# A change to a kernel

A Trainium2 kernel in raw Bass. Each change is traced through the code before it is run; then its result is given, and at the end why.

## The inputs

From the reference program:

~~~python
kernel_name = 'mk_seq_preln_d1_jaxref_r8_a20de1'
~~~

The reference program's inputs, by name, type and shape:

~~~text
L0_attn_x: float32 [8, 512, 128]
L0_attn_Wq: float32 [128, 128]
L0_attn_bq: float32 [128]
L0_attn_Wk: float32 [128, 128]
L0_attn_bk: float32 [128]
L0_attn_Wv: float32 [128, 128]
L0_attn_bv: float32 [128]
L0_attn_Wo: float32 [128, 128]
L0_attn_bo: float32 [128]
L0_ffn_Wqkv: float32 [6, 128, 3072]
L0_ffn_q_scale: float32 [6, 64]
L0_ffn_k_scale: float32 [6, 64]
L0_ffn_Wo: float32 [6, 1024, 128]
L0_ffn_ln_g: float32 [6, 128]
L0_ffn_ln_b: float32 [6, 128]
L0_ffn_W1: float32 [6, 128, 682]
L0_ffn_b1: float32 [6, 682]
L0_ffn_W2: float32 [6, 341, 128]
L0_ffn_b2: float32 [6, 128]
~~~

## The kernel

This version passes the check below. Parts that the changes do not touch are left out, as marked.

~~~python
from contextlib import ExitStack
import numpy as np
import concourse.bass as bass
from concourse import mybir
F32 = mybir.dt.float32
BF16 = mybir.dt.bfloat16
F32R = mybir.dt.float32r
ACT = mybir.ActivationFunctionType
ALU = mybir.AluOpType
AX = mybir.AxisListType.X
P = 128
NSEQ, SEQ, DIM = 8, 512, 128
TOK = NSEQ * SEQ
HEADS = 16
EPS = 1e-5
HD1, PADH = 8, 32
GROUPS = HEADS * PADH // P
HPG = P // PADH
QB = SEQ // P
UNITS = GROUPS * QB * HPG
SETS = UNITS // HPG
UNIT_LIST = [(g, b, i) for g in range(GROUPS) for b in range(QB) for i in range(HPG)]
TR_LAG, PV_LAG = 4, 6
N_PROBS = 8
WO_AT, RES_LN_AT, X_LN_AT, Q_AT, K_AT, V_AT, DIAG_AT = 8, 11, 17, 24, 27, 30, 42
V_STEP = 3
DEPTH, HD, WIN = 6, 64, 32
INNER = HEADS * HD
PAIRS = HEADS // 2
HALF_HD = HD // 2
QHEADS = P // HALF_HD
QUADS = HEADS // QHEADS
TOKS = SEQ // 2
STEPS = 2 * QUADS
BLK = 2 * WIN
KEYS = BLK + WIN
NBLK = SEQ // BLK
NB = TOKS // BLK
QK_SCALE = 8.0
DIM_INNER = int(DIM * 4 * 2 / 3)
CHUNKS = [(c, min(P, DIM_INNER - c)) for c in range(0, DIM_INNER, P)]
NC = len(CHUNKS)
MASKED = 1e30
def wait(eng, sem, value):
    if not (isinstance(value, int) and value <= 0):
        eng.wait_ge(sem, value)
def build_stage1(nc, d, res_sb, u_sb):
    with ExitStack() as st:
        def sb(name, shape, dt=F32):
            return st.enter_context(nc.sbuf_tensor(name, shape, dt))
        def sem(name):
            return st.enter_context(nc.semaphore(name))
        bank = [st.enter_context(nc.psum_tensor(f"s1_bank{i}", [P, 512], F32)) for i in range(8)]
        proj_bank, y_bank, tr_bank, score_bank = bank[0], bank[1], bank[2:4], bank[4:8]
# ... lines 55 to 87 left out
        S = {n: sem("s1_" + n) for n in names}
# ... lines 89 to 93 left out
        block = st.enter_context(nc.Block())
        def seq_of(t, s):
            return t[:, bass.ds(s * SEQ, SEQ)]
        def sequences(eng, prepare, unit, finish):
            def units(s, par, first=False, last=False):
                for t in range(UNITS):
                    unit(s, par, t, first, last)
# ... lines 101 to 109 left out
        def behind(s, par, t, lag, first):
            u = t - lag
            if u >= UNITS or (u < 0 and first):
                return None
            return (s, par, u) if u >= 0 else (s - 1, 1 - par, UNITS + u)
        def on_vector(u):
            return u % HPG == 0
        def pt(u):
            return S["pt_vector"] if on_vector(u) else S["pt_scalar"]
        def pt_count(s, u):
            if on_vector(u):
                return s * SETS + (u // HPG + 1)
            return s * (SETS * (HPG - 1)) + (u // HPG * (HPG - 1) + u % HPG)
        @block.sync
        def _(sp):
            for dst, src in loads:
                sp.dma_start(dst, src).then_inc(S["loaded"], 16)
        @block.gpsimd
        def _(pool):
            pool.memset(mean_w[:, :], 1.0 / DIM).then_inc(S["const_ready"], 1)
            pool.memset(eps[:, :], EPS).then_inc(S["const_ready"], 1)
            def normalise(s, u):
                n = P * (UNIT_LIST[u][1] + 1)
                pool.wait_ge(S["rden_done"], s * UNITS + (u + 1))
                row = probs[:, u % N_PROBS, 0:n]
                nc.gpsimd.tensor_tensor(row, row, rden[:, u:u + 1].to_broadcast([P, n]), ALU.mult)\
                  .then_inc(S["probs_done"], 1)
            with pool.Fori(0, NSEQ) as s:
                for u in range(UNITS):
                    normalise(s, u)
        def copy_out(eng_wait, copy, s, u, first):
            nb, of_set = UNIT_LIST[u][1] + 1, u // HPG
            eng_wait(S["tr_done"], s * UNITS + (u + 1))
            if not (first and of_set < 2):
                eng_wait(S["pv_done"], s * SETS + (of_set - 1))
            return copy(probs_t[:, of_set % 2, u % HPG, 0:nb, :].rearrange("p b q -> p (b q)"),
                        tr_bank[u % 2][:, 0:nb * P])
        @block.scalar
        def _(act):
            act.wait_ge(S["const_ready"], 2)
            def square(k):
                act.wait_ge(S["ln_xc"], k + 1)
                nc.scalar.activation(sq[:, :], xc[:, :], ACT.Square).then_inc(S["ln_sq"], 1)
            def inverse_std(k):
                act.wait_ge(S["ln_var"], k + 1)
                nc.scalar.activation(rstd[:, :], proj_bank[:, :], ACT.Ln, bias=eps[:, 0:1]).then_inc(S["ln_log"], 1)
                act.wait_ge(S["ln_log"], k + 1)
                nc.scalar.activation(rstd[:, :], rstd[:, :], ACT.Exp, scale=-0.5).then_inc(S["ln_rstd"], 1)
            def keys(s, par):
                act.wait_ge(S["proj_done"], s * (2 + QB) + 2)
                nc.scalar.activation(k_t[:, par, :], proj_bank[:, :], ACT.Identity, bias=bk[:, 0:1])\
                  .then_inc(S["k_ready"], 1)
            def prepare(s, par, k):
                act.wait_ge(S["loaded"], n_loaded)
                act.preload_act_table_set("natural_log_exp_and_others")
                square(k)
                inverse_std(k)
                keys(s, par)
            def finish(s, k):
                square(k)
                inverse_std(k)
            def unit(s, par, t, first, last):
                if t == 0:
                    act.preload_act_table_set("natural_log_exp_and_others")
                if t < UNITS:
                    n = P * (UNIT_LIST[t][1] + 1)
                    act.wait_ge(S["max_done"], s * UNITS + (t + 1))
                    if not (first and t < N_PROBS):
                        act.wait_ge(S["tr_done"], s * UNITS + (t - N_PROBS + 1))
                    nc.scalar.activation(probs[:, t % N_PROBS, 0:n], score_bank[t % 4][:, 0:n], ACT.Exp, scale=-1.0,
                                         bias=neg_max[:, t:t + 1], accum_out=den[:, t:t + 1]).then_inc(S["exp_done"], 1)
                of = behind(s, par, t, TR_LAG, first)
                if of and not on_vector(of[2]):
                    copy_out(act.wait_ge, lambda o, i: nc.scalar.activation(o, i, ACT.Copy), of[0], of[2], first)\
                        .then_inc(S["pt_scalar"], 1)
                of = behind(s, par, t, PV_LAG + 1, first)
                if of and (of[2] + 1) % (QB * HPG) == 0:
                    g = of[2] // (QB * HPG)
                    act.wait_ge(S["pv_done"], of[0] * SETS + (of[2] + 1) // HPG)
                    if g == 0 and not first:
                        act.wait_ge(S["wo_done"], of[0])
                    nc.scalar.activation(y_t[:, g, :], y_bank[:, :], ACT.Copy).then_inc(S["y_ready"], 1)
                if t < UNITS and not first:
                    if t == RES_LN_AT + 1:
                        square(2 * s)
                    if t == RES_LN_AT + 4:
                        inverse_std(2 * s)
                if t < UNITS and not last:
                    if t == X_LN_AT + 1:
                        square(2 * s + 1)
                    if t == X_LN_AT + 4:
                        inverse_std(2 * s + 1)
                    if t == K_AT + 1:
                        keys(s + 1, 1 - par)
            sequences(act, prepare, unit, finish)
        @block.vector
        def _(dve):
            dve.wait_ge(S["loaded"], n_loaded)
            nc.vector.tensor_copy(ident_b[:, :], ident[:, :]).then_inc(S["mask_ready"], 1)
            nc.vector.tensor_copy(causal_b[:, :], causal[:, :]).then_inc(S["mask_ready"], 1)
            def centre(k, src):
                wait(dve, S["ln_xn"], k)
                dve.wait_ge(S["ln_mean"], k + 1)
                nc.vector.tensor_tensor(xc[:, :], src, proj_bank[:, :], ALU.subtract).then_inc(S["ln_xc"], 1)
            def divide(k, dst):
                dve.wait_ge(S["ln_rstd"], k + 1)
                nc.vector.tensor_tensor(dst, xc[:, :], rstd[:, :], ALU.mult).then_inc(S["ln_xn"], 1)
            def queries(s):
                dve.wait_ge(S["proj_done"], s * (2 + QB) + 1)
                nc.vector.tensor_scalar(q_t[:, :], proj_bank[:, :], bq[:, 0:1], -float(HD1) ** -0.5, ALU.add, ALU.mult)\
                  .then_inc(S["q_ready"], 1)
            def values(s, par, b):
                dve.wait_ge(S["proj_done"], s * (2 + QB) + (2 + b + 1))
                nc.vector.tensor_tensor(v[:, par, b, :], proj_bank[:, :], bv[:, :], ALU.add).then_inc(S["v_ready"], 1)
            def diag(s, par, h):
                dve.wait_ge(S["q_ready"], s + 1)
                nc.vector.tensor_scalar(q_diag[:, par, h, :], q_t[:, :], own_rows[:, h:h + 1], None, ALU.mult)\
                  .then_inc(S["diag_done"], 1)
            def residual(s):
                dve.wait_ge(S["wo_done"], s + 1)
                nc.vector.scalar_tensor_tensor(seq_of(res_sb, s), proj_bank[:, :], bo[:, 0:1], seq_of(x_sb, s),
                                               ALU.add, ALU.add).then_inc(S["res_done"], 1)
            def prepare(s, par, k):
                centre(k, seq_of(x_sb, s))
                divide(k, xn[:, :])
                queries(s)
                for b in range(QB):
                    values(s, par, b)
                for h in range(HEADS):
                    diag(s, par, h)
            def finish(s, k):
                residual(s)
                dve.wait_ge(S["res_done"], s + 1)
                centre(k, seq_of(res_sb, s))
                divide(k, seq_of(u_sb, s))
# ... lines 245 to 279 left out
        def _(pe):
# ... lines 281 to 283 left out
            def mean(src):
                nc.tensor.matmul(proj_bank[:, :], mean_w[:, :], src, start=True, stop=True).then_inc(S["ln_mean"], 1)
            def var(k):
                pe.wait_ge(S["ln_sq"], k + 1)
                nc.tensor.matmul(proj_bank[:, :], mean_w[:, :], sq[:, :], start=True, stop=True).then_inc(S["ln_var"], 1)
            def project(w, ready, count):
                pe.wait_ge(ready, count)
                nc.tensor.matmul(proj_bank[:, :], w[:, :], xn[:, :], start=True, stop=True).then_inc(S["proj_done"], 1)
            def values(s, b):
                if b == 0:
                    pe.wait_ge(S["k_ready"], s + 1)
                else:
                    pe.wait_ge(S["v_ready"], s * QB + b)
                nc.tensor.matmul(proj_bank[:, :], xn[:, b * P:(b + 1) * P], wv[:, :], start=True, stop=True)\
                  .then_inc(S["proj_done"], 1)
            def output(s):
                pe.wait_ge(S["y_ready"], s * GROUPS + GROUPS)
                for g in range(GROUPS):
                    last = nc.tensor.matmul(proj_bank[:, :], wo[:, g, :], y_t[:, g, :],
                                            start=(g == 0), stop=(g == GROUPS - 1))
                last.then_inc(S["wo_done"], 1)
            def prepare(s, par, k):
                mean(seq_of(x_sb, s))
                var(k)
                project(wq, S["ln_xn"], k + 1)
                project(wk, S["q_ready"], s + 1)
                for b in range(QB):
                    values(s, b)
            def finish(s, k):
                output(s)
                pe.wait_ge(S["res_done"], s + 1)
                mean(seq_of(res_sb, s))
                var(k)
                pe.wait_ge(S["ln_xn"], k + 1)
            def unit(s, par, t, first, last):
# ... lines 319 to 321 left out
                if t < UNITS:
# ... lines 323 to 328 left out
                    nc.tensor.matmul(score_bank[t % 4][:, n - P:n], ident_b[:, :], causal_b[:, :],
                                     start=False, stop=True, skip_group_check=True).then_inc(S["score_done"], 1)
                of = behind(s, par, t, TR_LAG, first)
                if of:
# ... lines 333 to 361 left out
                if t < UNITS and not first:
                    if t == WO_AT:
                        output(s - 1)
                    if t == RES_LN_AT:
                        pe.wait_ge(S["res_done"], s)
                        mean(seq_of(res_sb, s - 1))
                    if t == RES_LN_AT + 3:
                        var(2 * s)
                if t < UNITS and not last:
                    if t == X_LN_AT:
                        if first:
                            pe.wait_ge(S["v_ready"], QB)
                        else:
                            pe.wait_ge(S["ln_log"], 2 * s + 1)
                        mean(seq_of(x_sb, s + 1))
                    if t == X_LN_AT + 3:
                        var(2 * s + 1)
# ... lines 379 to 385 left out
V_UNITS = [(half, j) for half in range(2) for j in range(NBLK)]
V_PER_STEP = len(V_UNITS) // STEPS
LAG_MIX, LAG_NORM, LAG_SCORE, LAG_VALUE = 1, 2, 3, 4
WO_STEP = LAG_VALUE
LN_STEP = WO_STEP + 1
POOL_Q = [(head, head // 2) for head in range(1, QHEADS)]
VECTOR_Q = [(0, 0)] + [(head, 1 - head // 2) for head in range(QHEADS)]
LN_SCALE = 2.0 ** 16
NORM_FLOOR = 1e-24
def build_stage2(nc, d, res_sb, u_sb, out, depth):
    with ExitStack() as st:
        def sb(name, shape, dt=F32):
            return st.enter_context(nc.sbuf_tensor(name, shape, dt))
        def sem(name):
            return st.enter_context(nc.semaphore(name))
        proj_ps = st.enter_context(nc.psum_tensor("s2_proj", [P, 2, 2, TOKS], F32))
        bank = [st.enter_context(nc.psum_tensor(f"s2_bank{i}", [P, 512], F32)) for i in range(2, 8)]
        ss_bank, score_bank, v_bank, y_bank = bank[0], bank[1:3], bank[3:5], bank[5]
        up_bank = [tuple(proj_ps[:, i, :, :].rearrange("p a t -> p (a t)") for i in range(2)),
                   (score_bank[0][:, :], score_bank[1][:, :]), (v_bank[0][:, :], v_bank[1][:, :])]
        w_high = sb("s2_w_high", [P, QUADS * 4 * P + INNER], F32R)
        w_rest = sb("s2_w_rest", [P, QUADS * 4 * P + INNER], F32R)
        wqk = [w[:, 0:QUADS * 4 * P].rearrange("p (a b n) -> p a b n", a=QUADS, b=4) for w in (w_high, w_rest)]
        wv = [w[:, QUADS * 4 * P:] for w in (w_high, w_rest)]
        wo = sb("s2_wo", [P, PAIRS, DIM])
        qk_scale = sb("s2_qk_scale", [P, 4])
        w1 = sb("s2_w1", [P, 2 * DIM_INNER])
        w2 = sb("s2_w2", [P, NC, DIM])
        vec = sb("s2_vec", [P, 2 + 2 * NC + 1])
        ln_g, ln_b, b2 = vec[:, 0:1], vec[:, 1:2], vec[:, 2 + 2 * NC:3 + 2 * NC]
        rot_cos = sb("s2_cos", [P, 2, 2, SEQ])
        rot_sin = sb("s2_sin", [P, 2, 2, SEQ])
# ... lines 418 to 444 left out
        xa = sb("s2_xa", [P, TOK])
        v_flat = v[:, :, :, :].rearrange("p a b n -> p (a b n)")
        gate = [v_flat[:, c * SEQ:(c + 1) * SEQ] for c in range(NC)]
        hid = [[v_flat[:, c * SEQ:(c + 1) * SEQ] for c in range((par + 1) * NC, (par + 2) * NC)] for par in range(2)]
# ... lines 449 to 453 left out
        S = {n: sem("s2_" + n) for n in names}
        N_ATTN_DMA, N_FFN_DMA = 6, 3
        NQP = len(POOL_Q)
        block = st.enter_context(nc.Block())
        def seq_of(t, s):
            return t[:, bass.ds(s * SEQ, SEQ)]
        def steps(eng, l, body):
            for p in range(STEPS):
                body(l, 0, p, True)
            with eng.Fori(1, NSEQ) as s:
                for p in range(STEPS):
                    body(l, s, p, False)
            for p in range(WO_STEP + 1):
                body(l, NSEQ, p, False)
        def live(s, p, lag, first):
            if first:
                return p >= lag
            return p < lag if isinstance(s, int) else True
        def step_no(l, s, p):
            return l * (NSEQ * STEPS) + s * STEPS + p
        def place(p, lag):
            m = (p - lag) % STEPS
            return m // 2, m % 2, m % 2
        @block.sync
        def _(sp):
            sp.dma_start(ident[:, :], d["c_ident"]).then_inc(S["const_in"], 16)
            sp.dma_start(by_sin[:, :, :, :].rearrange("p a b t -> p (a b t)")[:, 0:2 * NB * KEYS], d["c_band"])\
              .then_inc(S["const_in"], 16)
            sp.dma_start(same_head[:, :], d["c_same_head"]).then_inc(S["const_in"], 16)
            sp.wait_ge(S["zeroed"], 3)
            def layer(l, first):
                def of_layer(name):
                    a = d[name]
                    return (a[0:1] if first else a[bass.ds(l, 1)]).rearrange("o p n -> (o p) n")
                if not first:
                    sp.wait_ge(S["attn_res"], l * NSEQ)
                for dst, src in ((w_raw[:, 0:QUADS * 4 * P], of_layer("f_wqk")),
                                 (w_raw[:, QUADS * 4 * P:], of_layer("f_wv")),
                                 (wo[:, :, :].rearrange("p a n -> p (a n)"), of_layer("f_wo")),
                                 (qk_scale[:, :], of_layer("f_qk_scale")),
                                 (rot_cos[:, :, 0, :], d["c_cos"]), (rot_sin[:, :, 0, :], d["c_sin"])):
                    sp.dma_start(dst, src).then_inc(S["attn_w"], 16)
                def shifted(s):
                    at = s * SEQ if isinstance(s, int) else sp.snap(s * SEQ)
                    if not isinstance(s, int):
                        sp.wait_ge(S["xs_rest"], l * NSEQ + s)
                    sp.dma_start(xs_raw[0:64, WIN:WIN + SEQ], u_sb[0:64, bass.ds(at, SEQ)]).then_inc(S["xs_in"], 16)
                    sp.dma_start(xs_raw[64:128, WIN + 1:WIN + SEQ], u_sb[64:128, bass.ds(at, SEQ - 1)])\
                      .then_inc(S["xs_in"], 16)
                def shifted_ffn(s):
                    at = s * SEQ if isinstance(s, int) else sp.snap(s * SEQ)
                    sp.wait_ge(S["attn_res"], l * NSEQ + s + 1)
                    sp.dma_start(xf[0:64, :], u_sb[0:64, bass.ds(at, SEQ)]).then_inc(S["xf_in"], 16)
                    sp.dma_start(xf[64:128, 1:SEQ], u_sb[64:128, bass.ds(at, SEQ - 1)]).then_inc(S["xf_in"], 16)
                if not first:
                    sp.wait_ge(S["ffn_res"], (l - 1) * NSEQ + 1)
                shifted(0)
                if not first:
                    sp.wait_ge(S["ffn_res"], l * NSEQ)
                for dst, src in ((w1[:, :], of_layer("f_w1")),
                                 (w2[:, :, :].rearrange("p a n -> p (a n)"), of_layer("f_w2")),
                                 (vec[:, :], of_layer("f_vec"))):
                    sp.dma_start(dst, src).then_inc(S["ffn_w"], 16)
                with sp.Fori(1, NSEQ) as s:
                    shifted(s)
                    shifted_ffn(s - 1)
                shifted_ffn(NSEQ - 1)
            layer(0, True)
            if depth > 1:
                with sp.Fori(1, depth) as l:
                    layer(l, False)
            sp.wait_ge(S["sum_done"], 1)
            sp.dma_start(out, res_sb[:, :]).then_inc(S["stored"], 16)
            sp.wait_ge(S["stored"], 16)
        def write_q(eng, p, head, half):
            par = place(p, LAG_NORM)[2]
            src = slice(HALF_HD * head, HALF_HD * (head + 1))
            row = HD * half + HALF_HD * (head % 2)
            return eng.tensor_tensor(
                q_diag[row:row + HALF_HD, par, head // 2, :, head % 2, :],
                rotated[src, par, 0, half, :].rearrange("p (b q) -> p b q", q=BLK),
                inv_norm[src, par, 0, :].rearrange("p (b q) -> p b q", q=BLK), ALU.mult)
        def write_k(eng, p, pair, half):
            quad, toks, par = place(p, LAG_NORM)
            src, dst = slice(HD * pair, HD * (pair + 1)), slice(HD * half, HD * (half + 1))
            at = WIN + toks * TOKS
            return eng.tensor_tensor(k_t[dst, quad % 2, pair, at:at + TOKS], rotated[src, par, 1, half, :],
                                     inv_norm[src, par, 1, :], ALU.mult)
        def copy_out(eng_wait, copy, n, p, first):
            m = n - LAG_VALUE
            if not (first and p == LAG_VALUE):
                eng_wait(S["pv_done"], m)
            for h in range(2):
                eng_wait(S["tr_done"], 2 * m + (h + 1))
                copy(probs_t[0:KEYS, h, :, :, :].rearrange("p b h q -> p (b h q)"), score_bank[h][0:KEYS, :])\
                    .then_inc(S["pt_done"], 1)
        @block.gpsimd
        def _(pool):
# ... lines 552 to 559 left out
            def step(l, s, p, first):
                n = step_no(l, s, p)
                def rotate(half):
                    par = place(p, LAG_MIX)[2]
                    nc.gpsimd.tensor_tensor(rotated[:, par, :, half, :], rotated[:, par, :, half, :],
                                            by_sin[:, :, 1 - half, :], (ALU.subtract, ALU.add)[half])\
                      .then_inc(S["add_done"], 1)
                def normalise(h, written):
                    m, par = n - LAG_SCORE, place(p, LAG_SCORE)[2]
                    if written is not None:
                        pool.wait_ge(S["qd_done"], written)
                    pool.wait_ge(S["rden_done"], 2 * m + (h + 1))
                    part = probs[:, par, h, :, :]
                    by = rden[:, par, h, :].unsqueeze(2).to_broadcast([P, NB, KEYS])
                    nc.gpsimd.tensor_tensor(part, part, by, ALU.mult).then_inc(S["probs_done"], 1)
                norm, score = live(s, p, LAG_NORM, first), live(s, p, LAG_SCORE, first)
                mix = live(s, p, LAG_MIX, first)
                if p == 0 and live(s, p, 0, first):
                    pool.wait_ge(S["xs_high"], l * NSEQ + s + 1)
                    nc.gpsimd.tensor_tensor(xs_rest[:, :], xs_raw[:, :], xs_high[:, :].bitcast(F32), ALU.subtract)\
                      .then_inc(S["xs_rest"], 1)
                written = NQP * (n - LAG_NORM + 1) if norm else None
                if mix:
                    m = n - LAG_MIX
                    pool.wait_ge(S["sq_done"], m + 1)
                    nc.gpsimd.tensor_tensor(sq[:, :, 0, :], sq[:, :, 0, :], sq[:, :, 1, :], ALU.add)\
                      .then_inc(S["sqadd_done"], 1)
                if norm:
                    m = n - LAG_NORM
                    pool.wait_ge(S["inv_done"], m + 1)
                    pool.wait_ge(S["add_done"], 2 * m + 2)
                    if not (first and p < LAG_NORM + 2):
                        pool.wait_ge(S["score_done"], 2 * m - 2)
                    pool.wait_ge(S["add_done"], 2 * m + 2)
                    if mix:
                        pool.wait_ge(S["sqadd_done"], m + 2)
                    else:
                        pool.wait_ge(S["probs_done"], 2 * (n - LAG_SCORE))
                    for i, (head, half) in enumerate(POOL_Q):
                        if i:
                            pool.wait_ge(S["qd_done"], NQP * m + i)
                        write_q(nc.gpsimd, p, head, half).then_inc(S["qd_done"], 1)
                if score:
                    normalise(0, written)
                    normalise(1, None)
                if mix:
                    if norm and not score:
                        pool.wait_ge(S["qd_done"], written)
                    m = n - LAG_MIX
                    pool.wait_ge(S["prod_done"], 2 * m + 2)
                    rotate(0)
                    rotate(1)
# ... lines 612 to 627 left out
        def _(act):
            act.wait_ge(S["consts"], 4)
            def v_unit(l, s, p, i):
                q = p * V_PER_STEP + i
                half, j = V_UNITS[q]
                act.wait_ge(S["v_mm"], (l * NSEQ + s) * len(V_UNITS) + (q + 1))
                nc.scalar.activation(v[0:KEYS, half, j, :], v_bank[i][0:KEYS, :], ACT.Copy).then_inc(S["v_done"], 1)
            def centred_square(f):
                act.wait_ge(S["f_xc"], f + 1)
                nc.scalar.activation(rstd[:, :], xc[:, :], ACT.Square).then_inc(S["f_sq"], 1)
            def inverse_std(f):
                act.wait_ge(S["f_var"], f + 1)
                nc.scalar.activation(rstd[:, :], ss_bank[:, :], ACT.Ln, bias=eps[:, 0:1]).then_inc(S["f_log"], 1)
                act.wait_ge(S["f_log"], f + 1)
                nc.scalar.activation(rstd[:, :], rstd[:, :], ACT.Exp, scale=-0.5).then_inc(S["f_rstd"], 1)
            def step(l, s, p, first):
                n = step_no(l, s, p)
                full = live(s, p, 0, first)
                if p == 0:
                    act.preload_act_table_set("natural_log_exp_and_others")
                f = l * NSEQ + s - 1
                ln = full and not first
                if live(s, p, LAG_VALUE, first) and p > 0:
                    copy_out(act.wait_ge, lambda o, i: nc.scalar.activation(o, i, ACT.Copy), n, p, first)
                if full and p == 0:
                    act.wait_ge(S["xs_in"], (l * NSEQ + s) * 32 + 32)
                    if not first:
                        act.wait_ge(S["proj_done"], n)
                    nc.scalar.activation(xs_high[:, :], xs_raw[:, :], ACT.Copy).then_inc(S["xs_high"], 1)
                if full and p > 0:
                    v_unit(l, s, p, 0)
                if live(s, p, LAG_NORM, first):
                    m, par = n - LAG_NORM, place(p, LAG_NORM)[2]
                    act.wait_ge(S["guard_done"], m + 1)
                    nc.scalar.activation(inv_norm[:, par, :, :], inv_norm[:, par, :, :], ACT.Ln, scale=LN_SCALE)\
                      .then_inc(S["log_done"], 1)
                    act.wait_ge(S["log_done"], m + 1)
                    nc.scalar.activation(inv_norm[:, par, :, :], inv_norm[:, par, :, :], ACT.Exp, scale=-0.5,
                                         bias=ln_shift[:, 0:1]).then_inc(S["inv_done"], 1)
                if ln and p == LN_STEP + 1:
                    centred_square(f)
                if ln and p == LN_STEP + 2:
                    inverse_std(f)
                if live(s, p, LAG_SCORE, first):
                    m, par = n - LAG_SCORE, place(p, LAG_SCORE)[2]
                    if not (first and p < LAG_SCORE + 2):
                        act.wait_ge(S["tr_done"], 2 * m - 2)
                    for h in range(2):
                        act.wait_ge(S["max_done"], 2 * m + (h + 1))
                        for b in range(NB):
                            last = nc.scalar.activation(probs[:, par, h, b, :],
                                                        score_bank[h][:, b * KEYS:(b + 1) * KEYS], ACT.Exp,
                                                        scale=-1.0, bias=neg_max[:, par, h, b:b + 1],
                                                        accum_out=den[:, par, h, b:b + 1])
                        last.then_inc(S["exp_done"], 1)
                if full and p == 0:
                    v_unit(l, s, p, 0)
                if full:
                    v_unit(l, s, p, 1)
                if full:
                    act.wait_ge(S["proj_done"], n + 1)
                    if not (first and p == 0):
                        act.wait_ge(S["ss_done"], n)
                    nc.scalar.activation(sq[:, :, :, :], proj_ps[:, :, :, :], ACT.Square)\
                      .then_inc(S["sq_done"], 1)
                if live(s, p, LAG_VALUE, first):
                    m = n - LAG_VALUE
                    quad, half, _ = place(p, LAG_VALUE)
                    act.wait_ge(S["pv_done"], m + 1)
                    if p == LAG_VALUE and not first:
                        act.wait_ge(S["wo_done"], l * NSEQ + s)
                    nc.scalar.activation(y_t[:, 2 * quad:2 * quad + 2, half * TOKS:(half + 1) * TOKS],
                                         y_bank[:, :].rearrange("p (a t) -> p a t", a=2), ACT.Copy)\
                      .then_inc(S["y_done"], 1)
            def ffn_gate(f):
                for c, (_, m) in enumerate(CHUNKS):
                    act.wait_ge(S["f_up"], f * NC + (c + 1))
                    nc.scalar.activation(gate[c][0:m, :], up_bank[c][1][0:m, :], ACT.Gelu,
                                         bias=vec[0:m, 2 + NC + c:3 + NC + c]).then_inc(S["f_gate"], 1)
            with act.Fori(0, depth) as l:
                steps(act, l, step)
                f = l * NSEQ + NSEQ - 1
                centred_square(f)
                inverse_std(f)
                act.wait_ge(S["ffn_w"], l * (16 * N_FFN_DMA) + 16 * N_FFN_DMA)
                with act.Fori(0, NSEQ) as s:
                    ffn_gate(l * NSEQ + s)
        @block.vector
        def _(dve):
            dve.wait_ge(S["const_in"], 48)
            nc.vector.tensor_copy(ident_b[:, :], ident[:, :]).then_inc(S["cast"], 1)
            nc.vector.tensor_copy(band_b[:, :, :].rearrange("p a k -> p (a k)"),
                                  by_sin[:, :, :, :].rearrange("p a b t -> p (a b t)")[:, 0:2 * NB * KEYS])\
              .then_inc(S["cast"], 1)
            dve.wait_ge(S["consts"], 4)
            dve.wait_ge(S["cast"], 2)
            def centre(f):
                dve.wait_ge(S["f_mean"], f + 1)
                nc.vector.tensor_tensor(xc[:, :], xf[:, :], ss_bank[:, :], ALU.subtract).then_inc(S["f_xc"], 1)
            def divide(l, s):
                f = l * NSEQ + s
                dve.wait_ge(S["f_rstd"], f + 1)
                nc.vector.tensor_tensor(xc[:, :], xc[:, :], rstd[:, :], ALU.mult).then_inc(S["f_xn"], 1)
                dve.wait_ge(S["ffn_w"], l * (16 * N_FFN_DMA) + 16 * N_FFN_DMA)
                dve.wait_ge(S["f_xn"], f + 1)
                nc.vector.tensor_scalar(seq_of(xa, s), xc[:, :], ln_g, ln_b, ALU.mult, ALU.add).then_inc(S["f_xa"], 1)
            def step(l, s, p, first):
                n = step_no(l, s, p)
                ln = live(s, p, 0, first) and not first
                if ln and p == LN_STEP + 1:
                    centre(l * NSEQ + s - 1)
                norm, score = live(s, p, LAG_NORM, first), live(s, p, LAG_SCORE, first)
                def least(h):
                    m, par = n - LAG_SCORE, place(p, LAG_SCORE)[2]
                    dve.wait_ge(S["score_done"], 2 * m + (h + 1))
                    nc.vector.tensor_reduce(neg_max[:, par, h, :],
                                            score_bank[h][:, 0:NB * KEYS].rearrange("p (b k) -> p b k", k=KEYS),
                                            AX, ALU.min).then_inc(S["max_done"], 1)
                def inverse_sum(h):
                    m, par = n - LAG_SCORE, place(p, LAG_SCORE)[2]
                    dve.wait_ge(S["exp_done"], 2 * m + (h + 1))
                    nc.vector.reciprocal(rden[:, par, h, :], den[:, par, h, :]).then_inc(S["rden_done"], 1)
# ... lines 750 to 785 left out
                if live(s, p, 0, first):
# ... lines 787 to 789 left out
                    if not (first and p < 2):
                        dve.wait_ge(S["norm_done"], n - 1)
                        dve.wait_ge(S["qd_done"], NQP * (n - 1))
                    nc.vector.tensor_tensor(rotated[:, par, :, :, :], proj_ps[:, :, :, :], rot_cos[:, :, :, toks],
                                            ALU.mult).then_inc(S["prod_done"], 1)
                    if not (first and p == 0):
                        dve.wait_ge(S["add_done"], 2 * n)
                    nc.vector.tensor_tensor(by_sin[:, :, :, :], proj_ps[:, :, :, :], rot_sin[:, :, :, toks],
                                            ALU.mult).then_inc(S["prod_done"], 1)
                if not first and p == WO_STEP:
                    r = l * NSEQ + s
                    dve.wait_ge(S["wo_done"], r)
                    nc.vector.tensor_tensor(seq_of(u_sb, s - 1), y_bank[:, :], seq_of(u_sb, s - 1), ALU.add)\
                      .then_inc(S["attn_res"], 1)
                if ln and p == LN_STEP + 2:
                    divide(l, s - 1)
            def ffn_hidden(f, par):
                for c, (_, m) in enumerate(CHUNKS):
                    dve.wait_ge(S["f_gate"], f * NC + (c + 1))
                    nc.vector.scalar_tensor_tensor(hid[par][c][0:m, :], up_bank[c][0][0:m, :], vec[0:m, 2 + c:3 + c],
                                                   gate[c][0:m, :], ALU.add, ALU.mult).then_inc(S["f_hid"], 1)
            def ffn_add(f, s):
                dve.wait_ge(S["f_down"], f + 1)
                nc.vector.scalar_tensor_tensor(seq_of(u_sb, s), y_bank[:, :], b2, seq_of(u_sb, s),
                                               ALU.add, ALU.add).then_inc(S["ffn_res"], 1)
            with dve.Fori(0, depth) as l:
                dve.wait_ge(S["tables"], l * 8 + 8)
                steps(dve, l, step)
                dve.wait_ge(S["ffn_w"], l * (16 * N_FFN_DMA) + 16 * N_FFN_DMA)
                centre(l * NSEQ + NSEQ - 1)
                divide(l, NSEQ - 1)
                ffn_hidden(l * NSEQ, 0)
                ffn_hidden(l * NSEQ + 1, 1)
                ffn_add(l * NSEQ, 0)
                with dve.Fori(1, NSEQ // 2) as s2:
                    for par in range(2):
                        f = l * NSEQ + s2 * 2 + par
                        ffn_hidden(f, par)
                        ffn_add(f - 1, s2 * 2 + par - 1)
                ffn_add(l * NSEQ + NSEQ - 1, NSEQ - 1)
            dve.wait_ge(S["ffn_res"], depth * NSEQ)
            nc.vector.tensor_tensor(res_sb[:, :], res_sb[:, :], u_sb[:, :], ALU.add).then_inc(S["sum_done"], 1)
        @block.tensor
        def _(pe):
            pe.wait_ge(S["const_in"], 48)
            pe.wait_ge(S["consts"], 4)
            pe.wait_ge(S["cast"], 2)
            def v_unit(l, s, p, i, first):
                q = p * V_PER_STEP + i
                half, j = V_UNITS[q]
                if not (first and p == 0):
                    pe.wait_ge(S["v_done"], (l * NSEQ + s) * len(V_UNITS) + (q - V_PER_STEP + 1))
                toks, cols = slice(j * BLK, j * BLK + KEYS), slice(half * (INNER // 2), (half + 1) * (INNER // 2))
                out_ps = v_bank[i][0:KEYS, :]
                nc.tensor.matmul(out_ps, xs_high[:, toks], wv[0][:, cols], start=True, stop=False)
                nc.tensor.matmul(out_ps, xs_high[:, toks], wv[1][:, cols], start=False, stop=False)
                nc.tensor.matmul(out_ps, xs_rest[:, toks], wv[0][:, cols], start=False, stop=True)\
                  .then_inc(S["v_mm"], 1)
            def ffn_mean(f):
                pe.wait_ge(S["xf_in"], f * 32 + 32)
                nc.tensor.matmul(ss_bank[:, :], mean_w[:, :], xf[:, :], start=True, stop=True).then_inc(S["f_mean"], 1)
            def ffn_var(f):
                pe.wait_ge(S["f_sq"], f + 1)
                nc.tensor.matmul(ss_bank[:, :], mean_w[:, :], rstd[:, :], start=True, stop=True)\
                  .then_inc(S["f_var"], 1)
            def step(l, s, p, first):
                n = step_no(l, s, p)
                full = live(s, p, 0, first)
                if full and p > 0:
                    v_unit(l, s, p, 0, first)
                if live(s, p, LAG_SCORE, first):
                    m = n - LAG_SCORE
                    quad, half, par = place(p, LAG_SCORE)
                    pe.wait_ge(S["norm_done"], m + 1)
                    pe.wait_ge(S["qd_done"], NQP * (m + 1))
                    for h in range(2):
                        if not (first and p == LAG_SCORE):
                            pe.wait_ge(S["pt_done"], 2 * m + (h - 1))
                        nc.tensor.matmul(score_bank[h][:, 0:NB * KEYS], ident_b[:, :], band_b[:, half, :],
                                         start=True, stop=False, skip_group_check=True)
                        for b in range(NB):
                            at = half * TOKS + b * BLK
                            last = nc.tensor.matmul(
                                score_bank[h][:, b * KEYS:(b + 1) * KEYS],
                                q_diag[:, par, h, b, :, :].rearrange("p h q -> p (h q)"),
                                k_t[:, quad % 2, h, at:at + KEYS], start=False, stop=(b == NB - 1),
                                skip_group_check=True)
                        last.then_inc(S["score_done"], 1)
                if full and p == 0:
# ... lines 879 to 895 left out
                if full:
                    if not (first and p == 0):
                        pe.wait_ge(S["prod_done"], 2 * n)
                    quad, half, _ = place(p, 0)
                    at = WIN + half * TOKS
                    for i in range(2):
                        for c in range(2):
                            w = [part[:, quad, 2 * i + c, :] for part in wqk]
                            nc.tensor.matmul(proj_ps[:, i, c, :], w[0], xs_high[:, at:at + TOKS], start=True, stop=False)
                            nc.tensor.matmul(proj_ps[:, i, c, :], w[0], xs_rest[:, at:at + TOKS], start=False, stop=False)
                            last = nc.tensor.matmul(proj_ps[:, i, c, :], w[1], xs_high[:, at:at + TOKS],
                                                    start=False, stop=True)
                    last.then_inc(S["proj_done"], 1)
                def values():
                    if live(s, p, LAG_VALUE, first):
                        m = n - LAG_VALUE
                        quad, half, _ = place(p, LAG_VALUE)
                        of = l * NSEQ + s - (1 if p < LAG_VALUE else 0)
                        cols = quad // 2
                        pe.wait_ge(S["pt_done"], 2 * m + 2)
                        pe.wait_ge(S["v_done"], of * len(V_UNITS) + (cols * NBLK + (half + 1) * NB))
                        if p == WO_STEP and not first:
                            pe.wait_ge(S["attn_res"], l * NSEQ + s)
                        elif not (first and p == LAG_VALUE):
                            pe.wait_ge(S["y_done"], m)
                        for pair in range(2):
                            for b in range(NB):
                                for h in range(2):
                                    at = (((quad % 2) * 2 + pair) * 2 + h) * HD
                                    to = pair * TOKS + b * BLK
                                    last = nc.tensor.matmul(
                                        y_bank[HD * h:HD * (h + 1), to:to + BLK],
                                        v[0:KEYS, cols, half * NB + b, at:at + HD],
                                        probs_t[0:KEYS, pair, b, h, :], start=True, stop=True, tile_position=(0, HD * h))
                        last.then_inc(S["pv_done"], 1)
                def transposes():
                    if live(s, p, LAG_SCORE, first):
                        m, par = n - LAG_SCORE, place(p, LAG_SCORE)[2]
                        for h in range(2):
                            pe.wait_ge(S["probs_done"], 2 * m + (h + 1))
                            for b in range(NB):
                                last = nc.tensor.transpose(score_bank[h][0:KEYS, b * P:(b + 1) * P], probs[:, par, h, b, :],
                                                           ident[:, :])
                            last.then_inc(S["tr_done"], 1)
                if not first and p == WO_STEP:
                    pe.wait_ge(S["y_done"], step_no(l, s, 0))
                    for a in range(PAIRS):
                        last = nc.tensor.matmul(y_bank[:, :], wo[:, a, :], y_t[:, a, :],
                                                start=(a == 0), stop=(a == PAIRS - 1))
                    last.then_inc(S["wo_done"], 1)
                    transposes()
                    values()
                else:
                    values()
                    transposes()
                if full and not first and p in (LN_STEP, LN_STEP + 1):
                    pe.wait_ge(S["guard_done"], n)
                    (ffn_mean if p == LN_STEP else ffn_var)(l * NSEQ + s - 1)
            def ffn_up(f, s, c):
                at, m = CHUNKS[c]
                for i in range(2):
                    last = nc.tensor.matmul(up_bank[c][i][0:m, :], w1[:, i * DIM_INNER + at:i * DIM_INNER + at + m],
                                            seq_of(xa, s), start=True, stop=True)
                last.then_inc(S["f_up"], 1)
            def ffn_down(f, par, first=False):
                if not first:
                    pe.wait_ge(S["ffn_res"], f)
                for c, (_, m) in enumerate(CHUNKS):
                    pe.wait_ge(S["f_hid"], f * NC + (c + 1))
                    last = nc.tensor.matmul(y_bank[:, :], w2[0:m, c, :], hid[par][c][0:m, :],
                                            start=(c == 0), stop=(c == NC - 1))
                last.then_inc(S["f_down"], 1)
            def ffn_step(f, s, par, first=False):
                pe.wait_ge(S["f_xa"], f + 1)
                for c in range(NC):
                    pe.wait_ge(S["f_hid"], (f - 1) * NC + (c + 1))
                    ffn_up(f, s, c)
                ffn_down(f - 1, 1 - par, first)
            with pe.Fori(0, depth) as l:
                pe.wait_ge(S["attn_w"], l * (16 * N_ATTN_DMA) + 16 * N_ATTN_DMA)
                pe.wait_ge(S["w_rest"], l + 1)
                steps(pe, l, step)
                pe.wait_ge(S["ffn_w"], l * (16 * N_FFN_DMA) + 16 * N_FFN_DMA)
                pe.wait_ge(S["attn_res"], l * NSEQ + NSEQ)
                f = l * NSEQ + NSEQ - 1
                ffn_up(l * NSEQ, 0, 0)
                ffn_mean(f)
                ffn_up(l * NSEQ, 0, 1)
                ffn_var(f)
                ffn_up(l * NSEQ, 0, 2)
                ffn_step(l * NSEQ + 1, 1, 1, True)
                with pe.Fori(1, NSEQ // 2) as s2:
                    for par in range(2):
                        ffn_step(l * NSEQ + s2 * 2 + par, s2 * 2 + par, par)
                ffn_down(l * NSEQ + NSEQ - 1, 1)
def program(nc, d, out, depth=DEPTH):
    with ExitStack() as ctx:
        res_sb = ctx.enter_context(nc.sbuf_tensor("res", [P, TOK], F32))
        u_sb = ctx.enter_context(nc.sbuf_tensor("u", [P, TOK], F32))
        build_stage1(nc, d, res_sb, u_sb)
        build_stage2(nc, d, res_sb, u_sb, out, depth)
def shape_constants():
# ... lines 998 to 1006 left out
    def table(a):
        return np.concatenate([a.T] * QHEADS, axis=0)
# ... lines 1009 to 1013 left out
    band = np.tile(band[None, :, None, None, :], (2, 1, 2, NB, 1))
# ... lines 1015 to 1022 left out
def lay_out(i):
    def pad_heads(w):
        w = np.asarray(w)
        w = w.reshape(w.shape[:-1] + (HEADS, HD1))
        return np.pad(w, [(0, 0)] * (w.ndim - 1) + [(0, PADH - HD1)]).reshape(w.shape[:-2] + (HEADS * PADH,))
# ... lines 1028 to 1031 left out
    def four(s, half):
        return np.tile(s[:, half * HALF_HD:(half + 1) * HALF_HD], (1, QHEADS))
# ... lines 1034 to 1054 left out
def kernel(**inputs):
    import concourse.bacc as bacc
    from concourse.bass_utils import run_bass_kernel_spmd
    arrays = lay_out(inputs)
    nc = bacc.Bacc("TRN2", target_bir_lowering=False, num_devices=1)
    d = {k: nc.dram_tensor(k, a.shape, mybir.dt.from_np(a.dtype), kind="ExternalInput").ap() for k, a in arrays.items()}
    out = nc.dram_tensor("out", (P, TOK), F32, kind="ExternalOutput").ap()
    program(nc, d, out)
    r = run_bass_kernel_spmd(nc, [arrays], core_ids=[0])
    return np.ascontiguousarray(r.results[0]["out"].T).reshape(NSEQ, SEQ, DIM)
~~~

## The check

Each version is built for the chip and then run in the instruction-level simulator with its race detector on. The run must end, and the outputs must be finite and agree with the reference within bounds. A version can fail by a data race, a semaphore race, a deadlock, NaN or inf, wrong values, a read of memory that it has not written, or a refusal by the build. The simulator fills memory that was never written with NaN and refuses most reads of bytes that still belong to an earlier tile.

## Change 1, to the kernel above

~~~diff
--- before.py
+++ after.py
@@ -706,11 +706,15 @@
                                          bias=vec[0:m, 2 + NC + c:3 + NC + c]).then_inc(S["f_gate"], 1)
             with act.Fori(0, depth) as l:
                 steps(act, l, step)
+                act.wait_ge(S["ffn_w"], l * (16 * N_FFN_DMA) + 16 * N_FFN_DMA)
                 f = l * NSEQ + NSEQ - 1
+                ffn_gate(l * NSEQ)
+                ffn_gate(l * NSEQ + 1)
                 centred_square(f)
+                ffn_gate(l * NSEQ + 2)
                 inverse_std(f)
-                act.wait_ge(S["ffn_w"], l * (16 * N_FFN_DMA) + 16 * N_FFN_DMA)
-                with act.Fori(0, NSEQ) as s:
+                ffn_gate(l * NSEQ + 3)
+                with act.Fori(4, NSEQ) as s:
                     ffn_gate(l * NSEQ + s)
         @block.vector
         def _(dve):
@@ -731,6 +735,11 @@
                 dve.wait_ge(S["ffn_w"], l * (16 * N_FFN_DMA) + 16 * N_FFN_DMA)
                 dve.wait_ge(S["f_xn"], f + 1)
                 nc.vector.tensor_scalar(seq_of(xa, s), xc[:, :], ln_g, ln_b, ALU.mult, ALU.add).then_inc(S["f_xa"], 1)
+            def ffn_hidden(f, par):
+                for c, (_, m) in enumerate(CHUNKS):
+                    dve.wait_ge(S["f_gate"], f * NC + (c + 1))
+                    nc.vector.scalar_tensor_tensor(hid[par][c][0:m, :], up_bank[c][0][0:m, :], vec[0:m, 2 + c:3 + c],
+                                                   gate[c][0:m, :], ALU.add, ALU.mult).then_inc(S["f_hid"], 1)
             def step(l, s, p, first):
                 n = step_no(l, s, p)
                 ln = live(s, p, 0, first) and not first
@@ -796,6 +805,8 @@
                         dve.wait_ge(S["add_done"], 2 * n)
                     nc.vector.tensor_tensor(by_sin[:, :, :, :], proj_ps[:, :, :, :], rot_sin[:, :, :, toks],
                                             ALU.mult).then_inc(S["prod_done"], 1)
+                if s is NSEQ and p == WO_STEP:
+                    ffn_hidden(l * NSEQ, 0)
                 if not first and p == WO_STEP:
                     r = l * NSEQ + s
                     dve.wait_ge(S["wo_done"], r)
@@ -803,11 +814,6 @@
                       .then_inc(S["attn_res"], 1)
                 if ln and p == LN_STEP + 2:
                     divide(l, s - 1)
-            def ffn_hidden(f, par):
-                for c, (_, m) in enumerate(CHUNKS):
-                    dve.wait_ge(S["f_gate"], f * NC + (c + 1))
-                    nc.vector.scalar_tensor_tensor(hid[par][c][0:m, :], up_bank[c][0][0:m, :], vec[0:m, 2 + c:3 + c],
-                                                   gate[c][0:m, :], ALU.add, ALU.mult).then_inc(S["f_hid"], 1)
             def ffn_add(f, s):
                 dve.wait_ge(S["f_down"], f + 1)
                 nc.vector.scalar_tensor_tensor(seq_of(u_sb, s), y_bank[:, :], b2, seq_of(u_sb, s),
@@ -815,13 +821,15 @@
             with dve.Fori(0, depth) as l:
                 dve.wait_ge(S["tables"], l * 8 + 8)
                 steps(dve, l, step)
-                dve.wait_ge(S["ffn_w"], l * (16 * N_FFN_DMA) + 16 * N_FFN_DMA)
-                centre(l * NSEQ + NSEQ - 1)
-                divide(l, NSEQ - 1)
-                ffn_hidden(l * NSEQ, 0)
                 ffn_hidden(l * NSEQ + 1, 1)
                 ffn_add(l * NSEQ, 0)
-                with dve.Fori(1, NSEQ // 2) as s2:
+                centre(l * NSEQ + NSEQ - 1)
+                ffn_hidden(l * NSEQ + 2, 0)
+                ffn_add(l * NSEQ + 1, 1)
+                divide(l, NSEQ - 1)
+                ffn_hidden(l * NSEQ + 3, 1)
+                ffn_add(l * NSEQ + 2, 2)
+                with dve.Fori(2, NSEQ // 2) as s2:
                     for par in range(2):
                         f = l * NSEQ + s2 * 2 + par
                         ffn_hidden(f, par)
@@ -852,6 +860,12 @@
                 pe.wait_ge(S["f_sq"], f + 1)
                 nc.tensor.matmul(ss_bank[:, :], mean_w[:, :], rstd[:, :], start=True, stop=True)\
                   .then_inc(S["f_var"], 1)
+            def ffn_up(f, s, c):
+                at, m = CHUNKS[c]
+                for i in range(2):
+                    last = nc.tensor.matmul(up_bank[c][i][0:m, :], w1[:, i * DIM_INNER + at:i * DIM_INNER + at + m],
+                                            seq_of(xa, s), start=True, stop=True)
+                last.then_inc(S["f_up"], 1)
             def step(l, s, p, first):
                 n = step_no(l, s, p)
                 full = live(s, p, 0, first)
@@ -938,6 +952,8 @@
                                                            ident[:, :])
                             last.then_inc(S["tr_done"], 1)
                 if not first and p == WO_STEP:
+                    if s is NSEQ:
+                        ffn_up(l * NSEQ, 0, 1)
                     pe.wait_ge(S["y_done"], step_no(l, s, 0))
                     for a in range(PAIRS):
                         last = nc.tensor.matmul(y_bank[:, :], wo[:, a, :], y_t[:, a, :],
@@ -948,17 +964,21 @@
                 else:
                     values()
                     transposes()
+                if s is NSEQ and p in (1, 2):
+                    if p == 1:
+                        pe.wait_ge(S["ffn_w"], l * (16 * N_FFN_DMA) + 16 * N_FFN_DMA)
+                        pe.wait_ge(S["f_xa"], l * NSEQ + 1)
+                        pe.wait_ge(S["prod_done"], 2 * step_no(l, NSEQ, 0))
+                    else:
+                        pe.wait_ge(S["v_done"], (l * NSEQ + NSEQ) * len(V_UNITS))
+                    ffn_up(l * NSEQ, 0, (0, 2)[p - 1])
                 if full and not first and p in (LN_STEP, LN_STEP + 1):
                     pe.wait_ge(S["guard_done"], n)
                     (ffn_mean if p == LN_STEP else ffn_var)(l * NSEQ + s - 1)
-            def ffn_up(f, s, c):
-                at, m = CHUNKS[c]
-                for i in range(2):
-                    last = nc.tensor.matmul(up_bank[c][i][0:m, :], w1[:, i * DIM_INNER + at:i * DIM_INNER + at + m],
-                                            seq_of(xa, s), start=True, stop=True)
-                last.then_inc(S["f_up"], 1)
             def ffn_down(f, par, first=False):
-                if not first:
+                if first:
+                    pe.wait_ge(S["attn_res"], f + NSEQ)
+                else:
                     pe.wait_ge(S["ffn_res"], f)
                 for c, (_, m) in enumerate(CHUNKS):
                     pe.wait_ge(S["f_hid"], f * NC + (c + 1))
@@ -975,16 +995,13 @@
                 pe.wait_ge(S["attn_w"], l * (16 * N_ATTN_DMA) + 16 * N_ATTN_DMA)
                 pe.wait_ge(S["w_rest"], l + 1)
                 steps(pe, l, step)
-                pe.wait_ge(S["ffn_w"], l * (16 * N_FFN_DMA) + 16 * N_FFN_DMA)
-                pe.wait_ge(S["attn_res"], l * NSEQ + NSEQ)
                 f = l * NSEQ + NSEQ - 1
-                ffn_up(l * NSEQ, 0, 0)
+                ffn_step(l * NSEQ + 1, 1, 1, True)
                 ffn_mean(f)
-                ffn_up(l * NSEQ, 0, 1)
+                ffn_step(l * NSEQ + 2, 2, 0)
                 ffn_var(f)
-                ffn_up(l * NSEQ, 0, 2)
-                ffn_step(l * NSEQ + 1, 1, 1, True)
-                with pe.Fori(1, NSEQ // 2) as s2:
+                ffn_step(l * NSEQ + 3, 3, 1)
+                with pe.Fori(2, NSEQ // 2) as s2:
                     for par in range(2):
                         ffn_step(l * NSEQ + s2 * 2 + par, s2 * 2 + par, par)
                 ffn_down(l * NSEQ + NSEQ - 1, 1)
~~~

### Trace

1. The hunks in diff order.
 - ACT: the `ffn_w` wait moves ahead of the tail LayerNorm. Gates 0 to 3 are peeled off and interleaved with `centred_square` and `inverse_std`; the loop now starts at 4.
 - DVE: `ffn_hidden` is defined earlier, unchanged. In the tail at `p == WO_STEP`, `ffn_hidden(l * NSEQ, 0)` now runs before the `attn_res` addition.
 - DVE after `steps`: the `ffn_w` wait goes, and centre and divide are interleaved with hidden 1 to 3 and add 0 to 2. The loop starts at 2.
 - PE: `ffn_up` is defined earlier, unchanged. In the tail, c=0 is issued at p=1, c=2 at p=2 and c=1 at p=4. The banks are `proj_ps`, `v_bank` and `score_bank`, and the semaphore is `f_up`.
 - PE `ffn_down`: when `first`, it waits `attn_res` for `f + NSEQ`.
 - PE after `steps`: the `ffn_w` and `attn_res` waits go. Steps 1 to 3 are peeled around mean and var; the loop starts at 2.

2. Constants. QHEADS = 128/32 = 4, QUADS = 4, STEPS = 8. WO_STEP = 4 and LN_STEP = 5. DIM_INNER = 341, so CHUNKS have m = 128, 128, 85 and NC = 3. The tail calls `body(l, NSEQ, p, False)` for p = 0..4. `s is NSEQ` is true there, because the same int object is passed; in the `Fori` trips s is a loop value and the test is false. In the tail `live` is `p < lag`: mix at p=0, norm at 0 and 1, score at 0 to 2, value at 0 to 3.

3. c=0 at p=1 writes both `proj_ps` banks. Are their readers done? The last projection is step 63 of the layer. PE waits `prod_done >= 2 * step_no(l, NSEQ, 0)`, which is 128 for l=0, and that covers both DVE multiplications of step 63. The ACT Square also reads `proj_ps`. The lines that would tie it to PE (787-789 and 879-895) are left out. Pool's sum for m=63 waits `sq_done`, and the tail mix at p=0 is in the norm chain. No fault shows in the printed lines. The operands are ready: `f_xa >= 1` comes from `divide(l, 0)`, which ran at s=1, p=7, and `ffn_w` is waited explicitly.

4. c=2 at p=2 writes `v_bank`. PE waits `v_done >= (l*8 + 8) * 16`, which is every V unit of the layer, so the ACT copies out of those banks have finished. That closes the bank reuse.

5. c=1 at p=4 writes `score_bank`. The last content there is the transposes for m=63-0, issued at p=2 and copied out by ACT at p=3. The p=3 `values()` on PE waits `pt_done >= 2 * m + 2`, so those copies are complete before PE goes on to p=4. The write itself is safe against older readers.

6. Now the count on `f_up`. Each `ffn_up` ends with `last.then_inc(S["f_up"], 1)`. For layer 0, f=0, PE's order is:
 - p=1: `(0, 2)[0]` = 0, so chunk 0 brings `f_up` to 1.
 - p=2: `(0, 2)[1]` = 2, so chunk 2 brings `f_up` to 2.
 - p=4: chunk 1 brings `f_up` to 3.
 The consumer is `act.wait_ge(S["f_up"], f * NC + (c + 1))`, over c = 0, 1, 2. Chunk 0 waits for 1, which is right. Chunk 1 waits for 2, which chunk 2's matmul supplied. Chunk 2 waits for 3. Previously the order was 0, 1, 2 and the counts named the chunks; now the second and third are exchanged.

7. Does anything else order ACT's chunk 1 gate behind PE's chunk 1 matmul? The gate reads `up_bank[1][1]`, which is `score_bank[1]`. ACT's path to it: in tail p=3 it waits `pv_done >= m + 1` and copies `y_bank` into `y_t`. At p=4 no ACT branch is live except the table preload test, which is for p=0. Then comes the `ffn_w` wait, long met, then gate chunk 0 with `f_up >= 1`, then chunk 1 with `f_up >= 2`. All those values were reached by PE at p=3 or earlier. PE issues `ffn_up(l * NSEQ, 0, 1)` first thing at p=4, after the increment of `pv_done`, and its completion is first told by `f_up` = 3. So no edge runs from that matmul to the gate's read.

8. Could timing or engine order rescue it? PE issues chunk 1 about when ACT starts the `y_t` copy, and ACT has that copy and one gate to do. The matmul may finish first, but that is duration and not an ordering. The Trainium skill on the architecture says the engines run in parallel and synchronize only through semaphores. Its PSUM page adds that a TensorE write and a ScalarE read in one bank and quadrant at once is a collision, with colliding reads returning wrong data. A race detector judges the missing edge, and this pair has none.

9. DVE's `ffn_hidden(0, 0)` waits `f_gate` 1, 2, 3. Its chunk 1 reads `up_bank[1][0]`, `score_bank[0]`, on `f_gate >= 2`, which follows ACT's chunk 1 gate but not the matmul. The same gap is inherited. For chunk 2, `f_gate` = 3 follows `f_up` = 3, so it is ordered.

10. Remaining places. `gate` and `hid` alias `v`: ACT has `pv_done` for the last value step before gate 0, so PE's reads of `v` are over. Removed waits: DVE's `ffn_w` is still met by earlier divides, and PE's `attn_res` returns in `ffn_down(first)` as `l*8 + 8`, before `y_bank` is overwritten.
 Deadlock: DVE's tail hidden needs gates 0 to 2, hence chunk 1, which PE issues with no wait in front. PE step 1 then waits `f_hid` 1 to 3, and its down waits `attn_res`, which DVE adds after hidden. ACT gate 1 precedes `centred_square`, which needs centre after add 0 and `ffn_mean` after step 1. `ffn_var` after step 2 needs the square; gate 3 follows `inverse_std`. No cycle appears. Later steps issue chunks in order 0, 1, 2, so their counts name the right chunk.

11. Weighing. The exchange of chunks 1 and 2 in f=0 of every layer leaves ACT's read of `score_bank[1]`, and DVE's read of `score_bank[0]`, unordered with the matmuls that write them. The missing edge is there on every schedule. `f_up` has a single incrementing engine in queue order, so it is not a semaphore race; wrong values would be a consequence only if the read came early. The forecast is a data race on PSUM, first met at the end of layer 0's attention.

Verdict before the run: it fails with a data race (chance of passing: 4 in 100).

### Result

The version failed with a data race.

~~~text
PsumBankConflict: PSUM bank conflict (core 0): Activation READ(s2_bank4) and the earlier PE WRITE(s2_bank4) both use PSUM bank 4, partitions 0-31, and nothing orders them: the earlier instruction is PE instruction #7228 and engine Activation is only synchronized with PE instructions through #7226.
Prior Instruction I-11577 :  PE Matmult out=[dt.float32@s2_bank4_set:[[512, 128], [1, 512]]] in=[dt.float32@s2_xa_set:[[4096, 128], [1, 512]], dt.float32@s2_w1_set+469:[[682, 128], [1, 128]]] start_tensor_calc=True stop_tensor_calc=True tile_size=(128, 128) tile_position=(0, 0)  update:S[s2_f_up]++1
Current Instruction I-9125 : ACT Activation wait:S[s2_f_up]>=R[Activation_tmp_9122] out=[dt.float32@s2_v_set+512:[[8192, 128], [1, 512]]] in=[dt.float32@s2_bank4_set:[[512, 128], [1, 512]], dt.float32@s2_vec_set+6:[[9, 128], [1, 1]], 1, 0] func=ActivationFunctionType.Gelu  update:S[s2_f_gate]++1
~~~

## Trying a fix

Step 6 found it: PE #7228 is chunk 1's second matmul (w1 offset 469 = 341 + 128) into s2_bank4; I-9125 is gate chunk 1 (vec offset 6) waiting for 2. The repair needs 3 there; counting in `ffn_gate` keeps PE's early placement and DVE follows.

~~~diff
--- before.py
+++ after.py
@@ -700,7 +700,7 @@
                                          y_bank[:, :].rearrange("p (a t) -> p a t", a=2), ACT.Copy)\
                       .then_inc(S["y_done"], 1)
-            def ffn_gate(f):
+            def ffn_gate(f, counts=(1, 2, 3)):
                 for c, (_, m) in enumerate(CHUNKS):
-                    act.wait_ge(S["f_up"], f * NC + (c + 1))
+                    act.wait_ge(S["f_up"], f * NC + counts[c])
                     nc.scalar.activation(gate[c][0:m, :], up_bank[c][1][0:m, :], ACT.Gelu,
                                          bias=vec[0:m, 2 + NC + c:3 + NC + c]).then_inc(S["f_gate"], 1)
@@ -709,5 +709,5 @@
                 act.wait_ge(S["ffn_w"], l * (16 * N_FFN_DMA) + 16 * N_FFN_DMA)
                 f = l * NSEQ + NSEQ - 1
-                ffn_gate(l * NSEQ)
+                ffn_gate(l * NSEQ, (1, 3, 3))
                 ffn_gate(l * NSEQ + 1)
                 centred_square(f)
~~~

For f = 0 of each layer, gate chunk 1 now waits for 3, which the chunk 1 matmuls supply. `ffn_hidden` inherits that edge through `f_gate`, and `f_hid` keeps its order 0, 1, 2. PE issues chunk 1 with no wait in front, so no deadlock arises. What remains is a hidden fault in `proj_ps` reuse, where the Square's ordering likely rests on left-out lines, or in the interleaved LayerNorm. Both look closed. Chance of passing: 87 in 100.

The patched version passed the check.

The run confirms that a count of 3 before gate chunk 1 closes the race; the patched version was not run on a chip. The patch cures the fault and keeps PE's early placement. Gate chunk 2, whose matmuls are issued at p=2, still comes after gate chunk 1 and still waits for 3, as it did without the patch. Issuing PE's chunks in the order 0, 1, 2 is another place to mend. The forecast rests partly on left-out lines for the Square, and says so.

## Why change 1 failed

A count says how many increments have come, not which piece each one stands for; that follows from the code. That two engines on one bank need an order comes from the message and the Trainium skill's page on PSUM. Before the change, the same gate wait was protected by PE issuing the chunks in the order 0, 1, 2.

A chip is exposed too: a read overlapping the matmul is a `PSUM_COLLISION`, and an earlier read takes stale data (not run).

The trace in hindsight. The forecast was right. Steps 6 and 7 decided it and hold: the first counted `f_up` in PE's issue order, and the second showed that ACT has no other edge to the matmul. Step 3 partly rests on left-out lines and says so. The result confirms `score_bank[1]` as the bank reported. Step 9's second gap, DVE reading `score_bank[0]` on `f_gate` 2, is not named by the message; in the patched version that count follows a gate that waited for `f_up` 3, so the gap is closed. The passing run agrees with step 10's finding of no wait cycle: the patch raises one count, and PE still issues chunk 1 with no wait in front.

To carry over. When a change reorders work that all increments one counting semaphore, recount which pieces each value now stands for, and check that the pieces each waiter depends on are among them or are ordered by another edge.
